# A change to a kernel

A Trainium2 kernel in raw Bass for eight cores. Each change is traced through the code before it is run; then its result is given, and at the end why.

## The inputs

From the reference program:

~~~python
kernel_name = 'mk_conv_seq_d2_conv_nchw64_778ff8'
_drawn_inputs = setup_inputs
def setup_inputs(seed: int = 0):
    np.random.seed(seed)
    _w = jnp.asarray
    def _rec_inputs():
        import jax
        import jax.numpy as jnp
        _gk = jax.random.key(seed)
        x = -0.0009438 + 1 * jax.random.normal(jax.random.fold_in(_gk, 1), (2, 64, 96, 96), jnp.float32)
        return x
    x = _rec_inputs()
    def _L0_conv_setup():
        import jax, jax.numpy as jnp
        import numpy as np
        B, C, IC, H, W = (2, 64, 32, 96, 96)
        key = jax.random.key(seed)
        ks = jax.random.split(key, 8)
        s_in = 1.0 / np.sqrt(C)
        s_ic = 1.0 / np.sqrt(IC)
        return {'x': jax.random.normal(ks[0], (B, C, H, W), dtype=jnp.float32), 'Wg': jax.random.uniform(ks[1], (IC, C), jnp.float32, -s_in, s_in), 'bg': jax.random.uniform(ks[2], (IC,), jnp.float32, -s_in, s_in), 'Wt': jax.random.uniform(ks[3], (IC, C), jnp.float32, -s_in, s_in), 'bt': jax.random.uniform(ks[4], (IC,), jnp.float32, -s_in, s_in), 'Wp': jax.random.uniform(ks[5], (IC, C), jnp.float32, -s_in, s_in), 'bp': jax.random.uniform(ks[6], (IC,), jnp.float32, -s_in, s_in), 'Wo': jax.random.uniform(ks[7], (C, IC), jnp.float32, -s_ic, s_ic), 'bo': jax.random.uniform(jax.random.fold_in(key, 9), (C,), jnp.float32, -s_ic, s_ic)}
    _L0_conv_all = _L0_conv_setup()
    _L0_conv_in = {k: v for k, v in _L0_conv_all.items() if k in ('Wg', 'bg', 'Wt', 'bt', 'Wp', 'bp', 'Wo', 'bo', )}
    del _L0_conv_all
    def _L1_conv_setup():
        import jax, jax.numpy as jnp
        import numpy as np
        key = jax.random.key(seed)
        ks = jax.random.split(key, 7)
        B, C, H, W = (4, 64, 64, 64)
        C8 = C // 8
        return {'x': jax.random.normal(ks[0], (B, C, H, W), dtype=jnp.float32), 'Wq': jax.random.normal(ks[1], (C8, C), dtype=jnp.float32) * 0.05, 'bq': jax.random.normal(ks[2], (C8,), dtype=jnp.float32) * 0.05, 'Wk': jax.random.normal(ks[3], (C8, C), dtype=jnp.float32) * 0.05, 'bk': jax.random.normal(ks[4], (C8,), dtype=jnp.float32) * 0.05, 'Wv': jax.random.normal(ks[5], (C, C), dtype=jnp.float32) * 0.05, 'bv': jax.random.normal(ks[6], (C,), dtype=jnp.float32) * 0.05}
    _L1_conv_all = _L1_conv_setup()
    _L1_conv_in = {k: v for k, v in _L1_conv_all.items() if k in ('Wq', 'bq', 'Wk', 'bk', 'Wv', 'bv', )}
    del _L1_conv_all
    return {
        "x": x,
        "L0_conv_Wg": _L0_conv_in["Wg"],
        "L0_conv_bg": _L0_conv_in["bg"],
        "L0_conv_Wt": _L0_conv_in["Wt"],
        "L0_conv_bt": _L0_conv_in["bt"],
        "L0_conv_Wp": _L0_conv_in["Wp"],
        "L0_conv_bp": _L0_conv_in["bp"],
        "L0_conv_Wo": _L0_conv_in["Wo"],
        "L0_conv_bo": _L0_conv_in["bo"],
        "L1_conv_Wq": _L1_conv_in["Wq"],
        "L1_conv_bq": _L1_conv_in["bq"],
        "L1_conv_Wk": _L1_conv_in["Wk"],
        "L1_conv_bk": _L1_conv_in["bk"],
        "L1_conv_Wv": _L1_conv_in["Wv"],
        "L1_conv_bv": _L1_conv_in["bv"],
    }
def setup_inputs(seed=0):
    import zlib
    import numpy as np
    out = dict(_drawn_inputs(seed))
    spreads = {}
    factors = {'L0_conv_bt': 4.802, 'L0_conv_bp': 8.0, 'L1_conv_bq': 8.0, 'L1_conv_bk': 8.0}
    for name, (base, spread) in spreads.items():
        noise = np.random.default_rng([zlib.crc32(name.encode()), seed]).standard_normal(out[name].shape)
        drawn = base * np.exp(spread * noise) if base else spread * noise
        out[name] = jnp.asarray(drawn.astype(out[name].dtype))
    for name, factor in factors.items():
        out[name] = (out[name] * factor).astype(out[name].dtype)
    return out
~~~

## The kernel

This version passes the check below. Parts that the changes do not touch are left out, as marked.

~~~python
from contextlib import ExitStack
import concourse.bass as bass
from concourse import mybir
F32 = mybir.dt.float32
F32R = mybir.dt.float32r
ALU = mybir.AluOpType
ACT = mybir.ActivationFunctionType
AX = mybir.AxisListType
CORES = 8
C = 64
D = 32
DQ = 8
BANK = 512
K = 128
P3 = 3 * D
W_BT, W_BP = 0, 1
W_T = 2
W_P = W_T + 2 * P3
W_FIRST = W_P + 2 * P3
W_QK = W_FIRST
W_G = W_QK + 4 * D
W_V = W_G + 2 * D
W_O = W_V + 2 * C
W_BG = W_O + 4 * C
W_BV = W_BG + D
W_BQK = W_BV + C
W_BO, W_LOW, W_BLOW = W_BQK + 1, W_BQK + 2, W_BQK + 3
W_COLS = W_BQK + 4
def attention_kernel(nc, x, wpack, out):
    H = x.shape[1]
    N = 2 * H
    OWN = out.shape[1]
    T = N // 128
    TH = T // 2
    CH = H // BANK
    assert H % BANK == 0 and N % 128 == 0
    PARTS = CH
    PW = H // PARTS
    AU = -(-H // (2 * BANK))
    AW = [H // (4 * AU) * 2 + 2 * (u < H % (4 * AU) // 4) for u in range(AU)]
    A_AT = [2 * sum(AW[:u]) for u in range(AU)]
    A_UNITS = T * AU
    A_LEAD = 3
    RAW = 3
    assert 2 * sum(AW) == H and max(AW) <= BANK
    UW = 3 * BANK
    THIRDS = N // (2 * UW)
    QW = UW // 4
    ZW = 2 * QW
    P_SLOTS = 4
    TT = T // THIRDS
    B_UNITS = THIRDS * T * 2
    assert THIRDS * 2 * UW == N
    X1 = H // QW
    X_SETS = X1 // 4
    X_SET = H // X_SETS
    VT = 4
    V_JOBS = TH // VT
    CHANGE = [("qk", 0), ("qk", 1), ("qk", 2), ("v", 0), *[("x1", k) for k in range(4, 8)], ("qk", 3), ("v", 1),
              ("x1", 8), ("x1", 9), ("qk", 4), ("x1", 10), ("qk", 5), ("x1", 11), ("qk", 6), ("qk", 7), ("v", 2),
              ("qk", 8), ("qk", 9), ("scores", 0), ("qk", 10), ("qk", 11)]
    QK_BANKS = 3
    V_EARLY = sum(name == "v" for name, _ in CHANGE)
    V_AFTER = {j: V_EARLY + j - 1 for j in range(1, 1 + V_JOBS - V_EARLY)}
    assert X1 == 12 and V_JOBS % V_EARLY == 0
    BLOCKS = N // BANK
    OWN_BLOCKS = OWN // BANK
    EXTRA = OWN - OWN_BLOCKS * BANK
# ... lines 69 to 72 left out
    CHUNKS = [first_a[:2], first_b[:2], [first_a[2], first_b[2]]] + [others[k:k + 2] for k in range(0, len(others), 2)]
    NJ = len(CHUNKS)
    OWN_CHUNKS = 3
    JW = 2 * BANK
    X_RING = 2
    P_EARLY, P_LATE = 2, 4
    P_RING = P_EARLY + P_LATE
    KEPT = 8
    PIECES = [(k, c) for k in range(OWN_BLOCKS) for c in range(2)]
    PW1 = BANK // 2
    BUFFERS = 3
    GT1 = 4
    GROUPS = [range(0, 1), range(1, 2), range(2, 4)] + [range(t, t + GT1) for t in range(GT1, T - GT1, GT1)]
    GROUPS += [range(T - 4, T - 2), range(T - 2, T - 1), range(T - 1, T)]
    NG = len(GROUPS)
    GROUP_OF = {t: i for i, tiles in enumerate(GROUPS) for t in tiles}
    assert T % GT1 == 0 and KEPT % GT1 == 0
    FLUSHES = [range(t, t + GT1) for t in range(0, T, GT1)]
    NF = len(FLUSHES)
    FLUSH_OF = {t: i for i, tiles in enumerate(FLUSHES) for t in tiles}
    FLUSH_AT = {min(tiles.stop + GT1, T - 2): i for i, tiles in enumerate(FLUSHES[:-1])}
    READY = 6
    FILL_AFTER, at = {}, 0
# ... lines 96 to 101 left out
    SLOTS = []
# ... lines 103 to 107 left out
    SLOTS.append(("flush", NF - 1, 0))
    ctx = ExitStack()
    with ctx:
        def sb(name, shape, dt=F32, stack=ctx):
            return stack.enter_context(nc.sbuf_tensor(name, shape, dt))
        def sem(name):
            return ctx.enter_context(nc.semaphore(name))
        w = sb("w", [128, W_COLS])
        w_half = sb("w_half", [128, 2, P3])
        ident = sb("ident", [128, 128])
        ones = sb("ones", [128, D])
        warm = sb("warm", [128, 128])
        warm_exp = sb("warm_exp", [128, 1])
        x_sb = sb("x_sb", [128, H])
        th = sb("th", [K, N], F32R)
        psd = sb("psd", [K, N], F32R)
        with ExitStack() as l0:
            ph = sb("ph", [K, N], F32R, l0)
            gT = sb("gT", [128, T * D], F32, l0)
            part = sb("part", [128, T, AU], F32, l0)
            negmax = sb("negmax", [128, T], F32, l0)
            nmh = sb("nmh", [128, T], F32R, l0)
            nml = sb("nml", [128, T], F32, l0)
            nmT = sb("nmT", [TT, THIRDS, 2, 128], F32R, l0)
            with ExitStack() as pass_a:
                absd = sb("absd", [128, AU, 2, BANK], F32, pass_a)
                raw = sb("raw", [P3, 2 * (CH - 2) + RAW, BANK], F32, pass_a)
                phi_raw = sb("phi_raw", [P3, BANK], F32, pass_a)
            with ExitStack() as pass_b:
                p0 = sb("p0", [128, P_SLOTS, UW], F32, pass_b)
                psum_p = sb("psum_p", [128, 2, 2, 4, QW], F32, pass_b)
                z_sb = sb("z_sb", [128, 2, QW], F32, pass_b)
                yn = sb("yn", [128, 2 * THIRDS, QW], F32, pass_b)
        with ExitStack() as l1:
            vT = sb("vT", [128, T * C], F32, l1)
            p1_early = sb("p1_early", [128, P_EARLY, 2, JW], F32, l1)
            p1_third = sb("p1_third", [128, X_RING, JW], F32, l1)
            p1_extra = sb("p1_extra", [128, KEPT, 2, EXTRA], F32, l1)
            vw = sb("vw", [128, KEPT, OWN_CHUNKS, C], F32, l1)
# ... lines 147 to 159 left out
        ps = ctx.enter_context(nc.psum_tensor("ps", [128, 8, BANK], F32))
        warm_zero = sem("warm_zero")
        w_in, w_rest_in = sem("w_in"), sem("w_rest_in")
        x_in = [sem(f"x_in{k}") for k in range(PARTS)]
        id_zero, ident_done, ones_done, w_half_done = sem("id_zero"), sem("ident_done"), sem("ones_done"), sem("w_half_done")
        ones_rows, rest_zero = sem("ones_rows"), sem("rest_zero")
        phi_sum, phi_hi, phi_lo = sem("phi_sum"), sem("phi_hi"), sem("phi_lo")
        proj_mm, proj_hi, proj_lo = sem("proj_mm"), sem("proj_hi"), sem("proj_lo")
        d_mm, d_read, s_mm, s_max = sem("d_mm"), sem("d_read"), sem("s_mm"), sem("s_max")
        late_hi, late_lo, g_done = sem("late_hi"), sem("late_lo"), sem("g_done")
        nm_done, nm_hi, nm_lo, nm_t, nm_copied = (sem(n) for n in ("nm_done", "nm_hi", "nm_lo", "nm_t", "nm_copied"))
        nm_in = [sem(f"nm_in{k}") for k in range(THIRDS)]
        st_mm, p_exp, p_summed, p_used = sem("st_mm"), sem("p_exp"), sem("p_summed"), sem("p_used")
        y_copied, z_mm, z_copied, z_inv, y_done = (sem(n) for n in ("y_copied", "z_mm", "z_copied", "z_inv", "y_done"))
        q3_added = [sem(f"q3_added{u}") for u in range(2)]
        wo_mm, x1_done = sem("wo_mm"), sem("x1_done")
        q_zero, qk_mm, qk_hi_done, qk_done, k_in = (sem(n) for n in ("q_zero", "qk_mm", "qk_hi_done", "qk_done", "k_in"))
        q_in = [sem(f"q_in{k}") for k in range(X_SETS)]
        v_mm, v_out, v_done, last_vw_done = (sem(n) for n in ("v_mm", "v_out", "v_done", "last_vw_done"))
        t_mm, t_max, t_exp = sem("t_mm"), sem("t_max"), sem("t_exp")
        m_min, m_diff, m_exp, m_scaled = (sem(n) for n in ("m_min", "m_diff", "m_exp", "m_scaled"))
        m_sum, m_inv, m_weight, vw_done = (sem(n) for n in ("m_sum", "m_inv", "m_weight", "vw_done"))
        extra_kept, fill_mm, flush_mm, flush_added, own_added = (sem(n) for n in ("extra_kept", "fill_mm", "flush_mm", "flush_added", "own_added"))
        result_out = sem("result_out")
        FIRST_CHUNKS = 2
        FIRST_TILES = 16
        jobs = [("sum", 0), ("diff", 0), ("theta", 0), ("sum", 1), ("diff", 1), ("theta", 1)]
        def job_bank(k):
            return (2, 3, 6, 0, 1, 4)[k]
        GT = 3
        BLOCK_UNITS = BANK // 128 * AU
        AT_UNIT = {}
        psi = [(name, c) for c in range(FIRST_CHUNKS, CH) for name in ("psum", "pdiff")]
        for at, item in zip((4, 6, 8, 13, 17, 21, 25, 30, 34, 38, 42, 48, 53), psi[1:]):
# ... lines 194 to 196 left out
        for at, k in zip((72, 79, 92, 99), [h * CH + c for h in range(2) for c in range(FIRST_CHUNKS)]):
# ... lines 198 to 203 left out
        A_ORDER = [psi[0], ("diff", 0)]
# ... lines 205 to 211 left out
        RING = [item for item in A_ORDER if item[0] != "sum"]
        LATE = [item for item in RING if item[0] in ("theta", "phi", "psum", "pdiff")]
        PASSING = [item for item in LATE if item not in psi]
        DERIVED = [(c, h) for c in range(FIRST_CHUNKS, CH) for h in range(2)]
        DERIVE_FROM = LATE.index(psi[-1]) + 1
        assert DERIVE_FROM + len(DERIVED) <= len(LATE)
        def raw_slot(item):
            return psi.index(item) if item in psi else len(psi) + PASSING.index(item) % RAW
        def a_unit(g):
            return (g % FIRST_TILES, g // FIRST_TILES) if g < FIRST_TILES * AU else divmod(g, AU)
        def psd_items(u):
            last = -(-(A_AT[u] + 2 * AW[u]) // BANK) - 1
            return LATE.index(("pdiff", last)) + 1 if last >= FIRST_CHUNKS else 0
        stacks = {"theta": (th, W_T, 1, W_BT), "phi": (ph, W_P, 2, W_BP)}
        def ring_banks(d):
            return ps[:, 4 * (d % 2) + 2:4 * (d % 2) + 4, :]
        def stack_weights(name, k):
            half = k // CH
            return w[:, stacks[name][1] + half * P3:stacks[name][1] + (half + 1) * P3]
        def block_of_x(k):
            return x_sb[:, k % CH * BANK:(k % CH + 1) * BANK]
        def split_target(name, c):
            if name in ("sum", "diff", "psum", "pdiff"):
                at = int(name in ("diff", "pdiff")) * H + c * BANK
                return psd[0:P3, at:at + BANK], 2, W_BP if name in ("sum", "psum") else None
            dst, _, lo, bias = stacks[name]
            return dst[0:P3, c * BANK:(c + 1) * BANK], lo, bias
        def by_dma(g):
            t, h = divmod(g % (2 * T), 2)
            return 0 < t < T - 2 and t % 2 == h
        def dma_sums(g):
            return sum(by_dma(k) for k in range(g % 2, g + 1, 2))
        def q3_sums(u):
            return psd[:, u * QW:(u + 1) * QW].bitcast(F32)
        def exps_of(g):
            return 3 * (g // 2) + 2 + g % 2
        def v_bank(k):
            return ps[:, 7 if k <= V_EARLY else 6 + (k - V_EARLY - 1) % 2, :]
        def buffer(r):
            return ps[:, 2 * (r % BUFFERS):2 * (r % BUFFERS) + 2, :]
        def count(r, kind):
            return sum(s[0] == kind for s in SLOTS[:r + 1])
        def place(t):
            return GROUP_OF[t] % 2, t - GROUPS[GROUP_OF[t]].start
        def p1(t):
            return p1_early[:, t % P_RING] if t % P_RING < P_EARLY else p1_late[:, t % P_RING - P_EARLY]
        block = ctx.enter_context(nc.Block())
        @block.sync
        def _(sp):
            sp.dma_start(w[:, 0:W_FIRST], wpack[:, 0:W_FIRST]).then_inc(w_in, 16)
            for k in range(PARTS):
                sp.dma_start(x_sb[:, k * PW:(k + 1) * PW], x[:, k * PW:(k + 1) * PW]).then_inc(x_in[k], 16)
            sp.dma_start(w[:, W_FIRST:W_COLS], wpack[:, W_FIRST:W_COLS]).then_inc(w_rest_in, 16)
            sp.wait_ge(warm_zero, 1)
            for rest in (th, psd):
                sp.dma_start(rest[P3:K, :].bitcast(F32).rearrange("p (a n) -> p a n", n=128),
                             warm[P3:K, :].unsqueeze(1).broadcast_to((K - P3, N // 128, 128))).then_inc(rest_zero, 16)
            for third in range(THIRDS):
                if third < THIRDS - 1:
                    sp.wait_ge(d_read, RING.index(("maxima", third)) + 1)
                else:
                    sp.wait_ge(nm_copied, 1)
                for k in range(2):
                    sp.dma_start(th[P3 + k:P3 + k + 1, third * TT * 128:(third + 1) * TT * 128].bitcast(F32)
                                 .rearrange("a (t n) -> a t n", n=128),
                                 nmT[:, third, k, :].bitcast(F32)).then_inc(nm_in[third], 16)
            def move(dst, group, at, end):
                h = group % 2
                return sp.dma_start(dst[0:D, h * H + at:h * H + end].bitcast(F32),
                                    qk[D * group:D * group + D, at:end].bitcast(F32))
            def zero_rows(k, first, last):
                return sp.dma_start(psd[first:last, k * ZW:(k + 1) * ZW].bitcast(F32).rearrange("p (a n) -> p a n", n=128),
                                    warm[0:last - first, :].unsqueeze(1).broadcast_to((last - first, ZW // 128, 128)))
            for k in range(1, N // ZW):
                sp.wait_ge(p_summed, 32 * k)
                zero_rows(k, D, P3).then_inc(q_zero, 16)
            sp.wait_ge(z_mm, THIRDS)
            zero_rows(0, D, K).then_inc(q_zero, 16)
            for k in range(X_SETS):
                sp.wait_ge(qk_done, 4 * (k + 1))
                move(psd, 0, k * X_SET, (k + 1) * X_SET).then_inc(q_in[k], 16)
                move(psd, 1, k * X_SET, (k + 1) * X_SET).then_inc(q_in[k], 16)
                if k == 0:
                    move(th, 2, 0, X_SET).then_inc(q_in[k], 16)
            move(th, 2, X_SET, H).then_inc(k_in, 16)
            move(th, 3, 0, H).then_inc(k_in, 16)
            parts = [(k * BANK, (k + 1) * BANK, own_added, k + 1) for k in range(OWN_BLOCKS)]
            parts += [(OWN_BLOCKS * BANK, OWN, flush_added, NF)]
            for at, end, done, n in parts:
                sp.wait_ge(done, n)
                sp.dma_start(out[:, at:end], x_sb[:, at:end]).then_inc(result_out, 16)
            sp.wait_ge(result_out, 16 * len(parts))
        @block.tensor
        def _(pe):
            pe.wait_ge(warm_zero, 1)
            for _ in range(12):
                nc.tensor.matmul(ps[:, 7, 0:128], warm[:, :], warm[:, :], start=True, stop=True)
            pe.wait_ge(w_in, 16)
            pe.wait_ge(w_half_done, 4)
            for k, (name, c) in enumerate(jobs):
                if name == "sum":
                    pe.wait_ge(x_in[c], 16)
                lhs = w_half[:, int(name == "diff"), :] if name in ("sum", "diff") else stack_weights(name, c)
                nc.tensor.matmul(ps[0:P3, job_bank(k), :], lhs, block_of_x(c), start=True, stop=True).then_inc(proj_mm, 1)
            def half_unit(k, g, banks):
                t, u = a_unit(g)
                rows = P3 if g < FIRST_TILES * AU else K
                for c in range(2):
                    col = A_AT[u] + c * AW[u]
                    mm = nc.tensor.matmul(banks[:, c, 0:AW[u]], th[0:rows, t * 128:(t + 1) * 128],
                                          psd[0:rows, k * H + col:k * H + col + AW[u]], start=True, stop=True)
                return mm
            for n, (name, k) in enumerate(A_ORDER):
                if name == "sum":
                    if k == 1:
                        pe.wait_ge(proj_lo, len(jobs))
                    if k >= 2:
                        pe.wait_ge(s_max, k - 1)
                    half_unit(0, k, ps[:, 4 * (k % 2):4 * (k % 2) + 2, :]).then_inc(s_mm, 1)
                    continue
                d = RING.index((name, k))
# ... lines 333 to 358 left out
                else:
# ... lines 360 to 364 left out
                    mm = nc.tensor.matmul(banks[0:P3, 0, :], lhs, block_of_x(k), start=True, stop=True)
                mm.then_inc(d_mm, 1)
            pe.wait_ge(s_max, A_UNITS)
            pe.wait_ge(d_read, len(RING))
# ... lines 369 to 372 left out
            pe.wait_ge(g_done, 1)
            def scores0(pair, j):
                third, t = divmod(pair, T)
                if t == 0 and j == 0:
                    pe.wait_ge(nm_in[third], 32)
                for b in (2 * j, 2 * j + 1):
                    at = (third * 2 + b // 3) * UW + b % 3 * BANK
                    mm = nc.tensor.matmul(ps[:, b, :], ph[0:P3 + 2, t * 128:(t + 1) * 128], th[0:P3 + 2, at:at + BANK],
                                          start=True, stop=True)
                mm.then_inc(st_mm, 1)
            def products0(g):
                i = g % (2 * T)
                t = i // 2
                for q in range(4):
                    mm = nc.tensor.matmul(ps[D * q:D * q + D, 6 + g % 2, 0:QW], gT[:, t * D:(t + 1) * D],
                                          p0[:, g % P_SLOTS, q * QW:(q + 1) * QW],
                                          start=(i < 2), stop=False, skip_group_check=True)
                mm.then_inc(p_used, 1)
            def column_sums(third):
                pe.wait_ge(p_summed, (third + 1) * 2 * T)
                pe.wait_ge(y_copied, third + 1)
                for u in range(2):
                    pe.wait_ge(q3_added[u], 16 * dma_sums((third + 1) * 2 * T - 2 + u))
                    for q in range(4):
                        mm = nc.tensor.matmul(ps[D * q:D * q + D, 6 + u, 0:QW], ones[:, :], psum_p[:, third % 2, u, q, :],
                                              start=True, stop=(q < 3), skip_group_check=True)
                    mm = nc.tensor.matmul(ps[3 * D:4 * D, 6 + u, 0:QW], ones[:, :], q3_sums(u),
                                          start=False, stop=True, skip_group_check=True)
                mm.then_inc(z_mm, 1)
            def project_out(k):
                if k >= 4:
                    pe.wait_ge(x1_done, k - 3)
                pe.wait_ge(y_done, 2 * THIRDS - 2 + k // 4)
                for h in range(2):
                    mm = nc.tensor.matmul(ps[C * h:C * h + C, k % 4, 0:QW],
                                          w[:, W_O + C * (k % 4):W_O + C * (k % 4 + 1)],
                                          yn[:, THIRDS * h + k // 4, :], start=True, stop=True)
                mm.then_inc(wo_mm, 1)
            for j in range(3):
                scores0(0, j)
            k = THIRDS - 1
            pe.wait_ge(nm_lo, k + 1)
            nc.tensor.transpose(ps[0:TT, 6, 0:128], nmh[:, k * TT:(k + 1) * TT].bitcast(F32), ident[:, :])
            nc.tensor.transpose(ps[0:TT, 6, 128:256], nml[:, k * TT:(k + 1) * TT], ident[:, :]).then_inc(nm_t, 1)
            for pair in range(B_UNITS // 2):
                third, t = divmod(pair, T)
                for j in range(3):
                    pe.wait_ge(p_exp, 3 * pair + j + 1)
                    if pair + 1 < B_UNITS // 2:
                        scores0(pair + 1, j)
# ... lines 423 to 431 left out
            def project_qk(k):
                if k >= QK_BANKS:
                    pe.wait_ge(qk_done, k - QK_BANKS + 1)
                pe.wait_ge(x1_done, k + 1)
                nc.tensor.matmul(ps[:, 4 + k % QK_BANKS, 0:QW], w[:, W_QK:W_QK + 4 * D],
                                 x_sb[:, k * QW:(k + 1) * QW], start=True, stop=True).then_inc(qk_mm, 1)
            def project_v(k):
                if k == V_EARLY + 1:
                    pe.wait_ge(qk_done, X1)
                elif k:
                    pe.wait_ge(v_out, k if k <= V_EARLY else k - 1)
                pe.wait_ge(x1_done, -(-(k + 1) * VT * 128 // QW))
                for t in range(VT):
                    mm = nc.tensor.matmul(v_bank(k)[:, t * 2 * C:(t + 1) * 2 * C],
                                          x_sb[:, (k * VT + t) * 128:(k * VT + t + 1) * 128],
                                          w[:, W_V:W_V + 2 * C], start=True, stop=True)
                mm.then_inc(v_mm, 1)
            for k in range(1, 4):
                project_out(k)
            column_sums(THIRDS - 1)
            def scores1(r):
                _, t, j = SLOTS[r]
                if t == 0 and j in (0, 3, 6):
                    pe.wait_ge(q_in[j // 3], 16 * (3 if j == 0 else 2))
                if t == 0 and j == 0:
                    pe.wait_ge(q_zero, 16 * (N // ZW))
                for c in range(2):
                    at = CHUNKS[j][c] * BANK
                    mm = nc.tensor.matmul(buffer(r)[:, c, :], th[:, t * 128:(t + 1) * 128], psd[:, at:at + BANK],
                                          start=True, stop=True)
                mm.then_inc(t_mm, 1)
            for name, k in CHANGE:
                if name == "x1":
                    project_out(k)
                elif name == "qk":
                    if k == 2:
                        pe.wait_ge(z_copied, THIRDS)
                    project_qk(k)
                elif name == "v":
                    project_v(k)
                else:
                    scores1(k)
            def fill(t, piece):
                k, c = PIECES[piece]
                if piece == 0:
                    pe.wait_ge(*((vw_done, GROUP_OF[t] + 1) if t < T - 1 else (last_vw_done, 1)))
                for h in range(2):
                    mm = nc.tensor.matmul(ps[C * h:C * h + C, 6 + k, c * PW1:(c + 1) * PW1], vw[:, t % KEPT, h, :],
                                          p1(t)[:, h, k * BANK + c * PW1:k * BANK + (c + 1) * PW1],
                                          start=(t == 0 and c == 0), stop=(t == T - 1), skip_group_check=True)
                mm.then_inc(fill_mm, 1)
            for r, (kind, t, j) in enumerate(SLOTS):
                if r >= BUFFERS:
# ... lines 485 to 488 left out
                if kind == "flush":
# ... lines 490 to 497 left out
                    for n in tiles:
                        for h in range(2):
                            mm = nc.tensor.matmul(buffer(r)[C * h:C * h + C, 0, 0:EXTRA], vw[:, n % KEPT, 2, :],
                                                  p1_extra[:, n % KEPT, h, :], start=(n == tiles.start),
                                                  stop=(n == tiles.stop - 1))
                    mm.then_inc(flush_mm, 1)
                    continue
                if t == 0 and j == 2:
                    pe.wait_ge(qk_done, X1)
                if t == 0 and j in V_AFTER:
                    project_v(V_AFTER[j])
                if t == 1 and j == 0:
                    pe.wait_ge(k_in, 32)
                    pe.wait_ge(v_out, V_JOBS)
                if r:
# ... lines 513 to 516 left out
        def _(act):
# ... lines 518 to 528 left out
            def maxima_out(k, bank):
                return nc.scalar.activation(nmT[:, k], bank[0:TT, 0:256].rearrange("p (r n) -> p r n", r=2), ACT.Copy)
# ... lines 531 to 556 left out
            def products_out(third):
                act.wait_ge(p_used, (third + 1) * 2 * T)
                nc.scalar.activation(yn[:, third * 2:third * 2 + 2, :], ps[:, 6:8, 0:QW], ACT.Copy).then_inc(y_copied, 1)
            def sums_out(third):
                act.wait_ge(z_mm, third + 1)
                if third:
                    act.wait_ge(y_done, 2 * third)
                nc.scalar.activation(z_sb[:, :, :], ps[:, 6:8, 0:QW], ACT.Copy).then_inc(z_copied, 1)
            def slot_free(g):
                if g >= 0:
                    act.wait_ge(p_used, g + 1)
                    act.wait_ge(p_summed, g + 1)
                    if by_dma(g):
                        act.wait_ge(q3_added[g % 2], 16 * dma_sums(g))
            p_pairs = p0[:, :, :].rearrange("p s n -> p (s n)")
            for e in range(3 * B_UNITS // 2):
                pair, j = divmod(e, 3)
                third, t = divmod(pair, T)
                if e == 3:
                    act.wait_ge(nm_t, 1)
                    maxima_out(THIRDS - 1, ps[:, 6, :]).then_inc(nm_copied, 1)
                if third and t == 1 and j == 0:
                    products_out(third - 1)
                if third and t == 1 and j == 2:
                    sums_out(third - 1)
                act.wait_ge(st_mm, e + 1)
                if j < 2:
                    slot_free(2 * pair + j - P_SLOTS)
                at = pair * 2 % P_SLOTS * UW + j * 2 * BANK
                nc.scalar.activation(p_pairs[:, at:at + 2 * BANK], ps[:, 2 * j:2 * j + 2, :].rearrange("p a n -> p (a n)"),
                                     ACT.Exp).then_inc(p_exp, 1)
            products_out(THIRDS - 1)
            sums_out(THIRDS - 1)
            def qk_high(k):
                act.wait_ge(qk_mm, k + 1)
                if k >= QK_BANKS:
                    act.wait_ge(qk_done, k - QK_BANKS + 1)
                nc.scalar.activation(qk_hi[:, k % QK_BANKS, :], ps[:, 4 + k % QK_BANKS, 0:QW], ACT.Identity,
                                     bias=w[:, W_BLOW:W_BLOW + 1], scale=w[:, W_LOW:W_LOW + 1]).then_inc(qk_hi_done, 1)
            def v_copy(k):
                act.wait_ge(v_mm, k + 1)
                nc.scalar.activation(vT[:, :].rearrange("p (h t d) -> p h t d", h=2, d=C)[:, :, k * VT:(k + 1) * VT, :],
                                     v_bank(k).rearrange("p (t h d) -> p h t d", h=2, d=C), ACT.Copy).then_inc(v_out, 1)
# ... lines 600 to 604 left out
            def factors(i):
                act.wait_ge(m_diff, i + 1)
                f = factor[:, i % 2, 0:len(GROUPS[i]), :]
                nc.scalar.activation(f, f, ACT.Exp).then_inc(m_exp, 1)
            def last_factors():
                s = (NG - 1) % 2
                act.wait_ge(m_min, NG)
                act.wait_ge(vw_done, NG - 2)
                nc.scalar.activation(factor[:, s, 0, :], negm[:, s, 0, :], ACT.Exp, bias=least[:, s, 0:1], scale=-1.0)\
                    .then_inc(m_exp, 1)
            for r, (kind, t, j) in enumerate(SLOTS):
# ... lines 616 to 624 left out
                if j < 2:
                    if j == 0 and t == P_EARLY:
                        act.wait_ge(k_in, 32)
                    if j == 0 and t >= P_RING:
                        act.wait_ge(fill_mm, len(PIECES) * (t - P_RING + 1))
# ... lines 630 to 642 left out
        def _(dve):
            nc.vector.memset(warm[:, :], 0.0).then_inc(warm_zero, 1)
            dve.wait_ge(w_in, 16)
            for h in range(2):
# ... lines 647 to 662 left out
            def maxima(k):
                cols = slice(k * TT, (k + 1) * TT)
                dve.wait_ge(s_max, AU * TT * (k + 1))
                nc.vector.tensor_reduce(negmax[:, cols], part[:, cols, :], AX.X, ALU.max, negate=True).then_inc(nm_done, 1)
                dve.wait_ge(nm_done, k + 1)
                nc.vector.tensor_copy(nmh[:, cols], negmax[:, cols]).then_inc(nm_hi, 1)
                dve.wait_ge(nm_hi, k + 1)
                nc.vector.tensor_tensor(nml[:, cols], negmax[:, cols], nmh[:, cols].bitcast(F32), ALU.subtract)\
                    .then_inc(nm_lo, 1)
            for g in range(A_UNITS):
# ... lines 673 to 676 left out
                nc.vector.tensor_tensor_reduce(
                    out=d, in0=ps[:, 4 * (g % 2):4 * (g % 2) + 2, 0:AW[u]], in1=d, scale=1.0, scalar=-3.0e38,
                    op0=ALU.add, op1=ALU.max, accum_out=part[:, t, u:u + 1]).then_inc(s_max, 1)
                if t % TT == 0 and t and u == 1:
                    maxima(t // TT - 1)
            maxima(THIRDS - 1)
            def normalise(third, u):
                n = 2 * third + u + 1
                dve.wait_ge(z_copied, third + 1)
                dve.wait_ge(y_copied, third + 1)
                nc.vector.reciprocal(z_sb[:, u, :], z_sb[:, u, :]).then_inc(z_inv, 1)
                dve.wait_ge(z_inv, n)
                y = yn[:, third * 2 + u, :]
                nc.vector.tensor_tensor(y, y, z_sb[:, u, :], ALU.mult).then_inc(y_done, 1)
            for g in range(B_UNITS):
                third, i = divmod(g, 2 * T)
                if third and i in (4, 6):
                    normalise(third - 1, i // 2 - 2)
                dve.wait_ge(p_exp, exps_of(g))
                n = 3 if by_dma(g) else 4
                mine = p0[:, g % P_SLOTS, 0:n * QW].rearrange("p (q n) -> p q n", q=n)
                total = psum_p[:, third % 2, g % 2, 0:n, :]
                if i < 2:
                    if third >= 2:
                        dve.wait_ge(z_mm, third - 1)
                    nc.vector.tensor_copy(total, mine).then_inc(p_summed, 1)
                else:
                    dve.wait_ge(p_summed, g - 1)
                    nc.vector.tensor_tensor(total, mine, total, ALU.add).then_inc(p_summed, 1)
            def add_x(k):
                dve.wait_ge(wo_mm, k + 1)
                xs = x_sb[:, k * QW:(k + 1) * QW]
                nc.vector.scalar_tensor_tensor(out=xs, in0=ps[:, k % 4, 0:QW], scalar=w[:, W_BO:W_BO + 1],
                                               in1=xs, op0=ALU.add, op1=ALU.add).then_inc(x1_done, 1)
            def chunk_max(r):
                _, t, j = SLOTS[r]
                s, n = place(t)
                dve.wait_ge(t_mm, count(r, "scores"))
                nc.vector.tensor_reduce(negm[:, s, n, j:j + 1], buffer(r).rearrange("p a n -> p (a n)"),
                                        AX.X, ALU.max, negate=True).then_inc(t_max, 1)
            def qk_split(k):
                dve.wait_ge(qk_hi_done, k + 1)
                nc.vector.scalar_tensor_tensor(
                    out=qk[:, k * QW:(k + 1) * QW], in0=ps[:, 4 + k % QK_BANKS, 0:QW], scalar=w[:, W_BQK:W_BQK + 1],
                    in1=qk_hi[:, k % QK_BANKS, :].bitcast(F32), op0=ALU.add, op1=ALU.subtract).then_inc(qk_done, 1)
            for k in range(4):
                add_x(k)
# ... lines 724 to 737 left out
            def group_min(i):
                n = len(GROUPS[i])
                dve.wait_ge(t_max, GROUPS[i].stop * NJ)
                nc.vector.tensor_reduce(least[:, i % 2, 0:n], negm[:, i % 2, 0:n, :], AX.X, ALU.min).then_inc(m_min, 1)
            def invert(i):
                n = len(GROUPS[i])
                dve.wait_ge(m_sum, i + 1)
                if i >= 2:
                    dve.wait_ge(vw_done, i - 1)
                nc.vector.reciprocal(inv[:, i % 2, 0:n], tile_sum[:, i % 2, 0:n]).then_inc(m_inv, 1)
            def inverse(i):
                n = len(GROUPS[i])
                dve.wait_ge(m_scaled, i + 1)
                nc.vector.tensor_reduce(tile_sum[:, i % 2, 0:n], scaled[:, i % 2, 0:n, :], AX.X, ALU.add).then_inc(m_sum, 1)
                invert(i)
            def last_inverse():
                s = (NG - 1) % 2
                dve.wait_ge(m_exp, NG)
                dve.wait_ge(t_exp, T * NJ)
                nc.vector.tensor_tensor_reduce(out=scaled[:, s, 0, :], in0=factor[:, s, 0, :], in1=ssum[:, s, 0, :],
                                               scale=1.0, scalar=0.0, op0=ALU.mult, op1=ALU.add,
                                               accum_out=tile_sum[:, s, 0:1]).then_inc(m_sum, 1)
                invert(NG - 1)
            def weigh_last_v():
                s = (NG - 1) % 2
                dve.wait_ge(m_inv, NG)
                dve.wait_ge(v_done, V_JOBS // V_EARLY)
                for j in range(OWN_CHUNKS):
                    ins = nc.vector.tensor_scalar(vw[:, (T - 1) % KEPT, j, :], vT[:, (T - 1) * C:T * C],
                                                  factor[:, s, 0, j:j + 1], inv[:, s, 0:1], ALU.mult, ALU.mult)
                ins.then_inc(last_vw_done, 1)
            def add_own(k):
                dve.wait_ge(fill_mm, len(PIECES) * (T - 1) + 2 * (k + 1))
                xs = x_sb[:, k * BANK:(k + 1) * BANK]
                nc.vector.tensor_tensor(xs, ps[:, 6 + k, :], xs, ALU.add).then_inc(own_added, 1)
            for r, (kind, t, j) in enumerate(SLOTS):
                if kind == "flush":
# ... lines 775 to 782 left out
                    xs = x_sb[:, OWN_BLOCKS * BANK:OWN]
                    nc.vector.tensor_tensor(xs, buffer(r)[:, 0, 0:EXTRA], xs, ALU.add).then_inc(flush_added, 1)
                    continue
                _, n = place(t)
# ... lines 787 to 793 left out
        def _(pool):
            nc.gpsimd.memset(ones[:, :], 1.0).then_inc(ones_done, 1)
            nc.gpsimd.memset(ident[:, :], 0.0).then_inc(id_zero, 1)
            pool.wait_ge(id_zero, 1)
            nc.gpsimd.affine_select(out=ident[:, :], in_=ident[:, :], compare_op=ALU.not_equal, fill=1.0, base=0,
                                    pattern=[[-1, 128]], channel_multiplier=1).then_inc(ident_done, 1)
            pool.wait_ge(ident_done, 1)
            def derive_phi(n):
# ... lines 802 to 807 left out
                pool.wait_ge(phi_sum, n + 1)
                nc.gpsimd.tensor_copy(dst, phi_raw[:, :]).then_inc(phi_hi, 1)
                to = dst[D * lo:D * lo + D, :]
                pool.wait_ge(phi_hi, n + 1)
                nc.gpsimd.tensor_tensor(to, phi_raw[D * lo:D * lo + D, :], to.bitcast(F32), ALU.subtract)\
                    .then_inc(phi_lo, 1)
            for n, (name, k) in enumerate(LATE):
# ... lines 815 to 819 left out
                if n > DERIVE_FROM:
                    pool.wait_ge(phi_lo, min(n - DERIVE_FROM, len(DERIVED)))
                nc.gpsimd.tensor_copy(dst, raw[:, slot, :]).then_inc(late_hi, 1)
                to = dst[D * lo:D * lo + D, :]
                pool.wait_ge(late_hi, n + 1)
# ... lines 825 to 828 left out
                if n == DERIVE_FROM:
                    pool.wait_ge(phi_lo, 1)
                    nc.gpsimd.memset(ph[P3:P3 + 2, :].bitcast(F32), 1.0).then_inc(ones_rows, 1)
            pool.wait_ge(d_read, RING.index(("g", TH - GT)) + 1)
            pool.wait_ge(late_lo, len(LATE))
# ... lines 834 to 836 left out
            def differences(i):
                n, s = len(GROUPS[i]), i % 2
                pool.wait_ge(m_min, i + 1)
                if i >= 2:
                    pool.wait_ge(vw_done, i - 1)
                nc.gpsimd.tensor_tensor(factor[:, s, 0:n, :], least[:, s, 0:n].unsqueeze(2).broadcast_to((128, n, NJ)),
                                        negm[:, s, 0:n, :], ALU.subtract).then_inc(m_diff, 1)
            def scale_sums(i):
                n, s = len(GROUPS[i]), i % 2
                pool.wait_ge(m_exp, i + 1)
                pool.wait_ge(t_exp, GROUPS[i].stop * NJ)
                nc.gpsimd.tensor_tensor(scaled[:, s, 0:n, :], factor[:, s, 0:n, :], ssum[:, s, 0:n, :], ALU.mult)\
                    .then_inc(m_scaled, 1)
            for g in range(B_UNITS):
                if by_dma(g):
                    third, i = divmod(g, 2 * T)
                    n = dma_sums(g)
                    pool.wait_ge(p_exp, exps_of(g))
                    if n > 1:
                        pool.wait_ge(q3_added[g % 2], 16 * (n - 1))
                    source = p0[:, g % P_SLOTS, 3 * QW:4 * QW]
                    if i // 2 > 2:
                        nc.gpsimd.dma_start(q3_sums(g % 2), source, accum_op=ALU.add).then_inc(q3_added[g % 2], 16)
                    else:
                        if third:
                            pool.wait_ge(z_mm, third)
                        nc.gpsimd.dma_start(q3_sums(g % 2), source).then_inc(q3_added[g % 2], 16)
            def weigh_v(i):
                tiles = GROUPS[i]
                n, s, at = len(tiles), i % 2, tiles.start % KEPT
                pool.wait_ge(m_inv, i + 1)
                if i:
                    pool.wait_ge(vw_done, i)
                nc.gpsimd.tensor_tensor(weight[:, 0:n, :], factor[:, s, 0:n, 0:OWN_CHUNKS],
                                        inv[:, s, 0:n].unsqueeze(2).broadcast_to((128, n, OWN_CHUNKS)), ALU.mult)\
                    .then_inc(m_weight, 1)
                pool.wait_ge(m_weight, i + 1)
                if tiles.start >= KEPT:
                    pool.wait_ge(flush_mm, FLUSH_OF[tiles.stop - 1 - KEPT] + 1)
                    pool.wait_ge(fill_mm, len(PIECES) * (tiles.stop - KEPT))
                nc.gpsimd.tensor_tensor(
                    vw[:, at:at + n, :, :],
                    vT[:, tiles.start * C:tiles.stop * C].rearrange("p (t d) -> p t d", d=C).unsqueeze(2)
                    .broadcast_to((128, n, OWN_CHUNKS, C)),
                    weight[:, 0:n, :].unsqueeze(3).broadcast_to((128, n, OWN_CHUNKS, C)), ALU.mult).then_inc(vw_done, 1)
            for k in range(0, V_JOBS, V_EARLY):
                pool.wait_ge(v_out, k + V_EARLY)
                part_of_v = vT[:, :].rearrange("p (h t d) -> p h t d", h=2, d=C)[:, :, k * VT:(k + V_EARLY) * VT, :]
                nc.gpsimd.tensor_tensor(part_of_v, part_of_v, w[:, W_BV:W_BV + C].unsqueeze(1).unsqueeze(1)
                                        .broadcast_to((128, 2, V_EARLY * VT, C)), ALU.add).then_inc(v_done, 1)
            pool.wait_ge(v_done, V_JOBS // V_EARLY)
            for t in range(T):
# ... lines 889 to 910 left out
        for at, W, b, low in ((D * half, Wq, bq, 1), (D * (2 + half), Wk, bk, 2)):
# ... lines 912 to 926 left out
def kernel(**inputs):
# ... lines 928 to 931 left out
    B, _, HH, WW = a["x"].shape
    N = HH * WW
# ... lines 934 to 942 left out
        mine, rest = order[:own], order[own:]
# ... lines 944 to 947 left out
    aps = [nc.dram_tensor(n, v.shape, mybir.dt.from_np(v.dtype), kind="ExternalInput").ap() for n, v in maps[0].items()]
    out = nc.dram_tensor("out", (2 * C, own // 2), F32, kind="ExternalOutput").ap()
# ... lines 950 to 955 left out
~~~

## The check

Each version is built for the chip and then run in the instruction-level simulator with its race detector on. The run must end, and the outputs must be finite and agree with the reference within bounds. A version can fail by a data race, a semaphore race, a deadlock, NaN or inf, wrong values, a read of memory that it has not written, or a refusal by the build. The simulator fills memory that was never written with NaN and refuses most reads of bytes that still belong to an earlier tile.

## Change 1, to the kernel above

~~~diff
--- before.py
+++ after.py
@@ -46,11 +46,14 @@
     UW = 3 * BANK
     THIRDS = N // (2 * UW)
     QW = UW // 4
-    ZW = 2 * QW
-    P_SLOTS = 4
+    P_SLOTS, P_PAIRS = 6, 3
+    FREED = 2 * QW + 2 * UW
+    assert (N - FREED) % QW == 0
     TT = T // THIRDS
     B_UNITS = THIRDS * T * 2
     assert THIRDS * 2 * UW == N
+    ZERO_EACH = 28
+    ZEROS = (N - FREED) // QW + 2
     X1 = H // QW
     X_SETS = X1 // 4
     X_SET = H // X_SETS
@@ -120,7 +123,12 @@
         warm_exp = sb("warm_exp", [128, 1])
         x_sb = sb("x_sb", [128, H])
         th = sb("th", [K, N], F32R)
-        psd = sb("psd", [K, N], F32R)
+        with ExitStack() as pass_a:
+            psd = sb("psd", [K, N], F32R, pass_a)
+        with ExitStack() as pass_b:
+            q3 = sb("q3", [128, 2, QW], F32, pass_b)
+            p0_more = sb("p0_more", [128, 2 * UW], F32, pass_b)
+        qs = sb("qs", [K, N], F32R)
         with ExitStack() as l0:
             ph = sb("ph", [K, N], F32R, l0)
             gT = sb("gT", [128, T * D], F32, l0)
@@ -134,7 +142,7 @@
                 raw = sb("raw", [P3, 2 * (CH - 2) + RAW, BANK], F32, pass_a)
                 phi_raw = sb("phi_raw", [P3, BANK], F32, pass_a)
             with ExitStack() as pass_b:
-                p0 = sb("p0", [128, P_SLOTS, UW], F32, pass_b)
+                p0 = sb("p0", [128, P_PAIRS - 1, 2 * UW], F32, pass_b)
                 psum_p = sb("psum_p", [128, 2, 2, 4, QW], F32, pass_b)
                 z_sb = sb("z_sb", [128, 2, QW], F32, pass_b)
                 yn = sb("yn", [128, 2 * THIRDS, QW], F32, pass_b)
@@ -241,8 +249,11 @@
             return 0 < t < T - 2 and t % 2 == h
         def dma_sums(g):
             return sum(by_dma(k) for k in range(g % 2, g + 1, 2))
-        def q3_sums(u):
-            return psd[:, u * QW:(u + 1) * QW].bitcast(F32)
+        def p_pair(pair):
+            k = pair % P_PAIRS
+            return p0[:, k - 1, :] if k else p0_more[:, :]
+        def p_of(g):
+            return p_pair(g // 2)[:, g % 2 * UW:(g % 2 + 1) * UW]
         def exps_of(g):
             return 3 * (g // 2) + 2 + g % 2
         def v_bank(k):
@@ -279,18 +290,24 @@
                 h = group % 2
                 return sp.dma_start(dst[0:D, h * H + at:h * H + end].bitcast(F32),
                                     qk[D * group:D * group + D, at:end].bitcast(F32))
-            def zero_rows(k, first, last):
-                return sp.dma_start(psd[first:last, k * ZW:(k + 1) * ZW].bitcast(F32).rearrange("p (a n) -> p a n", n=128),
-                                    warm[0:last - first, :].unsqueeze(1).broadcast_to((last - first, ZW // 128, 128)))
-            for k in range(1, N // ZW):
-                sp.wait_ge(p_summed, 32 * k)
-                zero_rows(k, D, P3).then_inc(q_zero, 16)
+            def zero_rows(at, end):
+                return sp.dma_start(qs[D:K, at:end].bitcast(F32).rearrange("p (a n) -> p a n", n=128),
+                                    warm[0:K - D, :].unsqueeze(1).broadcast_to((K - D, (end - at) // 128, 128)))
+            for k, at in enumerate(range(FREED, N, QW)):
+                sp.wait_ge(p_summed, ZERO_EACH * (k + 1))
+                zero_rows(at, at + QW).then_inc(q_zero, 16)
+            g = 2 * (B_UNITS // 2 - P_PAIRS) + 1
+            sp.wait_ge(p_used, g + 1)
+            sp.wait_ge(p_summed, g + 1)
+            for u in range(2):
+                sp.wait_ge(q3_added[u], 16 * dma_sums(g - 1 + u))
+            zero_rows(2 * QW, FREED).then_inc(q_zero, 16)
             sp.wait_ge(z_mm, THIRDS)
-            zero_rows(0, D, K).then_inc(q_zero, 16)
+            zero_rows(0, 2 * QW).then_inc(q_zero, 16)
             for k in range(X_SETS):
                 sp.wait_ge(qk_done, 4 * (k + 1))
-                move(psd, 0, k * X_SET, (k + 1) * X_SET).then_inc(q_in[k], 16)
-                move(psd, 1, k * X_SET, (k + 1) * X_SET).then_inc(q_in[k], 16)
+                move(qs, 0, k * X_SET, (k + 1) * X_SET).then_inc(q_in[k], 16)
+                move(qs, 1, k * X_SET, (k + 1) * X_SET).then_inc(q_in[k], 16)
                 if k == 0:
                     move(th, 2, 0, X_SET).then_inc(q_in[k], 16)
             move(th, 2, X_SET, H).then_inc(k_in, 16)
@@ -385,7 +402,7 @@
                 t = i // 2
                 for q in range(4):
                     mm = nc.tensor.matmul(ps[D * q:D * q + D, 6 + g % 2, 0:QW], gT[:, t * D:(t + 1) * D],
-                                          p0[:, g % P_SLOTS, q * QW:(q + 1) * QW],
+                                          p_of(g)[:, q * QW:(q + 1) * QW],
                                           start=(i < 2), stop=False, skip_group_check=True)
                 mm.then_inc(p_used, 1)
             def column_sums(third):
@@ -396,7 +413,7 @@
                     for q in range(4):
                         mm = nc.tensor.matmul(ps[D * q:D * q + D, 6 + u, 0:QW], ones[:, :], psum_p[:, third % 2, u, q, :],
                                               start=True, stop=(q < 3), skip_group_check=True)
-                    mm = nc.tensor.matmul(ps[3 * D:4 * D, 6 + u, 0:QW], ones[:, :], q3_sums(u),
+                    mm = nc.tensor.matmul(ps[3 * D:4 * D, 6 + u, 0:QW], ones[:, :], q3[:, u, :],
                                           start=False, stop=True, skip_group_check=True)
                 mm.then_inc(z_mm, 1)
             def project_out(k):
@@ -454,10 +471,10 @@
                 if t == 0 and j in (0, 3, 6):
                     pe.wait_ge(q_in[j // 3], 16 * (3 if j == 0 else 2))
                 if t == 0 and j == 0:
-                    pe.wait_ge(q_zero, 16 * (N // ZW))
+                    pe.wait_ge(q_zero, 16 * ZEROS)
                 for c in range(2):
                     at = CHUNKS[j][c] * BANK
-                    mm = nc.tensor.matmul(buffer(r)[:, c, :], th[:, t * 128:(t + 1) * 128], psd[:, at:at + BANK],
+                    mm = nc.tensor.matmul(buffer(r)[:, c, :], th[:, t * 128:(t + 1) * 128], qs[:, at:at + BANK],
                                           start=True, stop=True)
                 mm.then_inc(t_mm, 1)
             for name, k in CHANGE:
@@ -568,7 +585,6 @@
                     act.wait_ge(p_summed, g + 1)
                     if by_dma(g):
                         act.wait_ge(q3_added[g % 2], 16 * dma_sums(g))
-            p_pairs = p0[:, :, :].rearrange("p s n -> p (s n)")
             for e in range(3 * B_UNITS // 2):
                 pair, j = divmod(e, 3)
                 third, t = divmod(pair, T)
@@ -582,8 +598,7 @@
                 act.wait_ge(st_mm, e + 1)
                 if j < 2:
                     slot_free(2 * pair + j - P_SLOTS)
-                at = pair * 2 % P_SLOTS * UW + j * 2 * BANK
-                nc.scalar.activation(p_pairs[:, at:at + 2 * BANK], ps[:, 2 * j:2 * j + 2, :].rearrange("p a n -> p (a n)"),
+                nc.scalar.activation(p_pair(pair)[:, j * 2 * BANK:(j + 1) * 2 * BANK], ps[:, 2 * j:2 * j + 2, :].rearrange("p a n -> p (a n)"),
                                      ACT.Exp).then_inc(p_exp, 1)
             products_out(THIRDS - 1)
             sums_out(THIRDS - 1)
@@ -694,7 +709,7 @@
                     normalise(third - 1, i // 2 - 2)
                 dve.wait_ge(p_exp, exps_of(g))
                 n = 3 if by_dma(g) else 4
-                mine = p0[:, g % P_SLOTS, 0:n * QW].rearrange("p (q n) -> p q n", q=n)
+                mine = p_of(g)[:, 0:n * QW].rearrange("p (q n) -> p q n", q=n)
                 total = psum_p[:, third % 2, g % 2, 0:n, :]
                 if i < 2:
                     if third >= 2:
@@ -854,13 +869,13 @@
                     pool.wait_ge(p_exp, exps_of(g))
                     if n > 1:
                         pool.wait_ge(q3_added[g % 2], 16 * (n - 1))
-                    source = p0[:, g % P_SLOTS, 3 * QW:4 * QW]
+                    source = p_of(g)[:, 3 * QW:4 * QW]
                     if i // 2 > 2:
-                        nc.gpsimd.dma_start(q3_sums(g % 2), source, accum_op=ALU.add).then_inc(q3_added[g % 2], 16)
+                        nc.gpsimd.dma_start(q3[:, g % 2, :], source, accum_op=ALU.add).then_inc(q3_added[g % 2], 16)
                     else:
                         if third:
                             pool.wait_ge(z_mm, third)
-                        nc.gpsimd.dma_start(q3_sums(g % 2), source).then_inc(q3_added[g % 2], 16)
+                        nc.gpsimd.dma_start(q3[:, g % 2, :], source).then_inc(q3_added[g % 2], 16)
             def weigh_v(i):
                 tiles = GROUPS[i]
                 n, s, at = len(tiles), i % 2, tiles.start % KEPT
~~~

### Trace

1. Hunks in the order of the diff.
 - Constants: `ZW` goes, `P_SLOTS` becomes 6, and `P_PAIRS`, `FREED`, `ZERO_EACH`, `ZEROS` arrive.
 - SBUF: `psd` is scoped; `q3` and `p0_more` are scoped after it; `qs` is allocated after both.
 - `p0` becomes `[128, 2, 2*UW]`.
 - Helpers: `q3_sums` goes; `p_pair` and `p_of` arrive.
 - SP: zeroing now targets `qs`, with waits on `p_summed`, `p_used`, `q3_added`, `z_mm`; moves go to `qs`.
 - PE: `products0` reads `p_of(g)`, `column_sums` reads `q3`, `scores1` waits for `16 * ZEROS` and reads `qs`.
 - ACT: the exponential writes `p_pair(pair)`.
 - DVE: `mine` comes from `p_of(g)`.
 - Pool: the q3 DMAs use `p_of(g)` and `q3`.

2. Constants. N = 9216, H = 4608, T = 72, UW = 1536, THIRDS = 3, QW = 384, B_UNITS = 432, hence 216 pairs. FREED = 768 + 3072 = 3840 columns. N - FREED = 5376 = 14 * 384, so the assert holds. ZEROS = 16.

3. Layout. `psd` and `qs` are each 36864 bytes per partition. `q3` is 3072 bytes and `p0_more` 12288, together 15360 = 3840 * 4. `q3` lies over columns 0..768 and `p0_more` over columns 768..3840 of both `psd` and `qs`. `p0` holds 2 * 3072 elements, exactly the former 4 * 1536, so everything allocated later keeps its address and the total does not grow.

4. Does the first exponential overwrite `psd` while pass A still reads it? Pair 0 has `k = 0`, so ACT writes `p0_more` at e = 0. It first executes `act.wait_ge(st_mm, e + 1)`. PE issues `scores0(0, 0)` after `pe.wait_ge(s_max, A_UNITS)` and `pe.wait_ge(d_read, len(RING))`, so every pass-A score matmul has finished and its result has been consumed. The Trainium skill's TensorE page also states that matmuls complete in program order. The writers of `psd` (first splits, Pool's late splits, zero rows by DMA) fed those matmuls. The PE waits on the late ones are in left-out lines, but the `K`-row matmuls of a passing version need them, and they precede s_max reaching A_UNITS. Closed.

5. Older overlay of `p0` on `absd`, `raw`: pair 1 now first writes the bytes that pair 0 wrote before, and pair 2 those of pair 1. These writes come later than before, still behind `st_mm`; nothing moves earlier there.

6. Slot reuse by hand. Pairs 0, 1, 2 use `p0_more`, `p0[0]`, `p0[1]`; pair 3 returns to `p0_more`. For pair 3, j = 0 calls `slot_free(0)` and j = 1 calls `slot_free(1)`: units 0 and 1, the former tenants. j = 0 writes columns 0..1024, inside unit 0. j = 1 writes 1024..2048, spanning both, with both waits already taken. j = 2 writes 2048..3072. Pair 108 calls for units 210 and 211, pair 105; both pairs are 0 modulo 3. The last, pair 215, calls for 424 and 425, pair 212; both are 2 modulo 3. Each wait covers PE (`p_used`), DVE (`p_summed`) and, where used, the DMA read (`q3_added`).

7. Do readers see the complete unit? `exps_of(426)` = 641 covers e = 639 and 640, columns 0..2048 of pair 213, beyond the 1536 of the even unit. `exps_of(427)` = 642 covers all three. Shapes: `p_pair(pair)[:, j*1024:(j+1)*1024]` is `[128, 1024]`, matching two PSUM banks. `p_of(g)[:, 0:n * QW]` divides into n times 384. The q3 source is `[128, 384]`, as is `q3[:, u, :]`; both are F32, so the accumulate casts nothing and comes from the GpSimd queue, which the skill requires for accumulation.

8. Is `q3` written before it is accumulated or read? Parity 1 starts at t = 1 and parity 0 at t = 2; both satisfy `i // 2 <= 2` and copy plainly, over 128 partitions and 384 columns. Accumulates start at t = 3 and t = 4, each behind `16 * (n - 1)`. A new third's copy waits for `z_mm, third`, after PE read the old sums. No stale or partial sum results.

9. Early zeroing. k = 0 waits for `p_summed` 28 and zeros columns 3840..4224; k = 7 waits for 224; k = 13 waits for 392 and zeros 8832..9216. 392 stays below 432. No pass-B tensor lies there, and any `p_summed` at all puts the pass-A reads of `psd` in the past. The pattern is 96 rows by 3 by 128 on both sides; rows 32..128 from `warm` rows 0..96.

10. Zeroing over `p0_more`: could a tenant still be live? g = 2 * 213 + 1 = 427, and 213 is 0 modulo 3; pairs 214 and 215 live in `p0`. Pair 213 is thus the last tenant. SP waits for `p_used` 428 and `p_summed` 428, which cover PE and DVE, and through `p_exp` 642 the ACT writes. Pool reads: unit 427 is t = 69, odd with h = 1, so a DMA reads it; unit 426 is not by DMA. `dma_sums(426)` = 3 * 34 = 102 and `dma_sums(427)` = 3 * 35 = 105. These are the final totals, and each accumulate waited for the preceding one, so no partial count can satisfy them. The write covers 768..3840 and leaves `q3` alone.

11. Zeroing over `q3` waits for `z_mm` 3, issued after both q3 matmuls of the last third. Moves into rows 0..32 follow in SP's program order, so they inherit the waits of step 10. They do not overlap the zeros in rows.

12. Is all of `qs` written under its name? Rows 32..128: 14 pieces, then 768..3840, then 0..768, together 9216 columns. Rows 0..32: two groups for three sets of 1536, giving 0..4608 and 4608..9216. Old rows 96..128 relied on `rest_zero`; the new writes include them. `scores1` waits for 256 = 16 * 16, the full total, and for `q_in` before each set, with `th` unchanged. No NaN enters.

13. A cycle? SP now blocks on `p_used` 428 and `q3_added` before `z_mm`. PE, ACT, DVE and Pool need nothing from SP after `nm_in`, sent earlier, until `scores1`. Six slots only loosen ACT; PSUM banks remain guarded by `p_exp` and the unchanged third-boundary waits. No cycle appears.

14. Weighing. No fault survived. The riskiest access is ACT's first write into `p0_more` over `psd`, closed by `pe.wait_ge(s_max, A_UNITS)` ahead of `st_mm`; next is the zeroing at 768..3840, closed by waits on its last tenant's three readers. Forecast: the version passes.

Verdict before the run: it passes the check (chance of passing: 91 in 100).

### Result

The version passed the check. It also gave the right result on a Trainium2 chip.

## Why change 1 passed

A near version read memory that it had not written, or went out of bounds:

~~~text
RuntimeError: Attempt to read data for sbuf tensor qs (id: 17) accessed memory that's potentially conflicting with
  - p0_more (line 112, 
~~~

From that version to this one (the hunks that bear on the fault; 5 others are left out):

~~~diff
--- before.py
+++ after.py
@@ -48,8 +48,11 @@
     QW = UW // 4
     P_SLOTS, P_PAIRS = 6, 3
+    FREED = 2 * QW + 2 * UW
+    assert (N - FREED) % QW == 0
     TT = T // THIRDS
     B_UNITS = THIRDS * T * 2
     assert THIRDS * 2 * UW == N
-    ZERO_EARLY = 4
+    ZERO_EACH = 28
+    ZEROS = (N - FREED) // QW + 2
     X1 = H // QW
     X_SETS = X1 // 4
@@ -290,10 +291,18 @@
                 return sp.dma_start(dst[0:D, h * H + at:h * H + end].bitcast(F32),
                                     qk[D * group:D * group + D, at:end].bitcast(F32))
-            def zero_rows(k):
-                return sp.dma_start(th[D:K, k * BANK:(k + 1) * BANK].bitcast(F32).rearrange("p (a n) -> p a n", n=128),
-                                    warm[0:K - D, :].unsqueeze(1).broadcast_to((K - D, BANK // 128, 128)))
-            sp.wait_ge(st_mm, 3 * B_UNITS // 2)
-            for k in range(ZERO_EARLY):
-                zero_rows(k).then_inc(th_zero, 16)
+            def zero_rows(at, end):
+                return sp.dma_start(qs[D:K, at:end].bitcast(F32).rearrange("p (a n) -> p a n", n=128),
+                                    warm[0:K - D, :].unsqueeze(1).broadcast_to((K - D, (end - at) // 128, 128)))
+            for k, at in enumerate(range(FREED, N, QW)):
+                sp.wait_ge(p_summed, ZERO_EACH * (k + 1))
+                zero_rows(at, at + QW).then_inc(q_zero, 16)
+            g = 2 * (B_UNITS // 2 - P_PAIRS) + 1
+            sp.wait_ge(p_used, g + 1)
+            sp.wait_ge(p_summed, g + 1)
+            for u in range(2):
+                sp.wait_ge(q3_added[u], 16 * dma_sums(g - 1 + u))
+            zero_rows(2 * QW, FREED).then_inc(q_zero, 16)
+            sp.wait_ge(z_mm, THIRDS)
+            zero_rows(0, 2 * QW).then_inc(q_zero, 16)
             for k in range(X_SETS):
                 sp.wait_ge(qk_done, 4 * (k + 1))
@@ -304,6 +313,4 @@
             move(th, 2, X_SET, H).then_inc(k_in, 16)
             move(th, 3, 0, H).then_inc(k_in, 16)
-            for k in range(ZERO_EARLY, BLOCKS):
-                zero_rows(k).then_inc(th_zero, 16)
             parts = [(k * BANK, (k + 1) * BANK, own_added, k + 1) for k in range(OWN_BLOCKS)]
             parts += [(OWN_BLOCKS * BANK, OWN, flush_added, NF)]
@@ -464,6 +471,6 @@
                 if t == 0 and j in (0, 3, 6):
                     pe.wait_ge(q_in[j // 3], 16 * (3 if j == 0 else 2))
-                if t % (BANK // 128) == 0 and j == 0:
-                    pe.wait_ge(th_zero, 16 * max(ZERO_EARLY, t // (BANK // 128) + 1))
+                if t == 0 and j == 0:
+                    pe.wait_ge(q_zero, 16 * ZEROS)
                 for c in range(2):
                     at = CHUNKS[j][c] * BANK
~~~

The weakest place is the overlay: `q3` and `p0_more` lie over columns 0..3840 of `qs`, while `scores1` reads all 128 rows of `qs[:, at:at + BANK]`. The moves fill only rows 0..32. Every other row must be rewritten under `qs`'s name, after the last reader of the overlaid tensor that lies on the same bytes.

`qs[D:K, at:end]` does this in 14 pieces over columns 3840..9216, then 768..3840, then 0..768. PE waits for `16 * ZEROS` = 256, the full total of 16 DMAs. The middle piece waits for `p_used` and `p_summed` at 428 and `q3_added` at 16 times 102 and 105, which cover the readers of pair 213, the last tenant of `p0_more`. The piece over `q3` waits for `z_mm` at `THIRDS`.

The near version zeroed `th[D:K, ...]` instead, and its `scores1` waited on `th_zero`. Zeros in `th` cancel finite rubbish arithmetically, but rows 32..128 of `qs` remained unwritten and, in the overlay, still belonged to `p0_more`. The message names a read of `qs` and the tensor `p0_more`; it prints no rows, and the differing lines supply them. The deciding rule is the check's: most reads of bytes that still belong to an earlier tile are refused, and this matmul's read is one of them. Before the change, `psd` was one tensor throughout, so no ownership passed; `rest_zero`, the pieces for `k` from 1 and, last, `zero_rows(0, D, K)` cleared the rows that the moves do not fill.

The trace in hindsight. The forecast was right. Step 12 decided it by adding the zero pieces and moves up to all of `qs`; steps 10 and 11 ordered the overlaid pieces, and 102, 105 and 428 recount correctly. Step 12 is false in "Old rows 96..128 relied on `rest_zero`": over columns 0..768 the old q3 sums overwrote those rows, and `zero_rows(0, D, K)` rewrote them; reliance on `rest_zero` held for columns 768..9216. Step 4 rested partly on left-out PE waits for the late splits; the clean run settles that doubt for the simulator, and the right result on a Trainium2 chip is a separate observation.

To carry over. When an operand is given a new SBUF tensor laid over scratch, add up its writes over every row and column the matmul reads, and check that each follows the last reader of the scratch that lies on the same bytes; zeroing the other operand does not make unwritten bytes readable.
